# A change to a kernel

A Trainium2 kernel in Tile for eight cores. Each change is traced through the code before it is run; then its result is given, and at the end why.

## The inputs

From the reference program:

~~~python
kernel_name = 'mk_metaformer_d1_conv_nchw384_r2_16ce35'
~~~

The reference program's inputs, by name, type and shape, before any split over the cores:

~~~text
x: bfloat16 [16, 192, 32, 32]
L0_conv_temperature: bfloat16 [8, 1, 1]
L0_conv_qkv_w: bfloat16 [576, 192]
L0_conv_qkv_b: bfloat16 [576]
L0_conv_proj_w: bfloat16 [192, 192]
L0_conv_proj_b: bfloat16 [192]
L0_ffn_gate_w: bfloat16 [192, 4]
L0_ffn_gate_b: bfloat16 [4]
L0_ffn_w1: bfloat16 [4, 192, 768]
L0_ffn_b1: bfloat16 [4, 768]
L0_ffn_w2: bfloat16 [4, 768, 192]
L0_ffn_b2: bfloat16 [4, 192]
~~~

## The kernel

This version passes the check below. Parts that the changes do not touch are left out, as marked.

~~~python
import math
from concourse import bass, mybir
from concourse.masks import make_identity
BF = mybir.dt.bfloat16
F32 = mybir.dt.float32
I32 = mybir.dt.int32
ACT = mybir.ActivationFunctionType
OP = mybir.AluOpType
AX = mybir.AxisListType
ET = mybir.EngineType
def input_shard_spec():
    return {"x": (("core_a", "core_b", "hbm"), None, None, None)}
def kernel(tc, ins, outs):
# ... lines 14 to 18 left out
    PE, DVE, SC, POOL, SP = nc.tensor, nc.vector, nc.scalar, nc.gpsimd, nc.sync
    with (
        tc.sbuf_pool(name="const", bufs=1) as cp,
        tc.sbuf_pool(name="work", bufs=2) as wk,
        tc.sbuf_pool(name="small", bufs=4) as sm,
        tc.sbuf_pool(name="probs", bufs=6) as pp,
        tc.psum_pool(name="ps_s", bufs=3) as ps_s,
        tc.psum_pool(name="ps_o", bufs=1) as ps_o,
        tc.psum_pool(name="ps_m", bufs=1) as ps_m,
        tc.manual_schedule(engines={ET.PE, ET.Activation, ET.DVE, ET.Pool}),
    ):
# ... lines 30 to 59 left out
        wTp = cp.tile([96, 2, 2, 4, 32], BF, name="wTp")
        blk = cp.tile([128, 128], BF, name="blk")
        ones = cp.tile([96, 96], BF, name="ones")
        eps6 = cp.tile([96, 1], F32, name="eps6")
        make_identity(nc, ident[:])
        DVE.memset(ones[:], 1.0)
        DVE.memset(eps6[:], 1e-6)
        DVE.memset(wTp[:], 0.0)
        POOL.memset(blk[:], 0.0)
        for h in range(4):
# ... lines 70 to 76 stand in the diff
            return ps_m.tile(shape, dt, name=name, tag="m")
        def rsqrt(dst, src, shape, tag):
            y0 = sm.tile(shape, F32, name="y0", tag=tag + "y0", bufs=1)
            a = sm.tile(shape, F32, name="ra", tag=tag + "ra", bufs=1)
            y1 = sm.tile(shape, F32, name="y1", tag=tag + "y1", bufs=1)
            def guess():
                DVE.tensor_scalar(y0[:].bitcast(I32), src.bitcast(I32), -0.5, float(0x5F3759DF), OP.mult, OP.add)
            def it(cur, nxt):
                DVE.scalar_tensor_tensor(a[:], cur, -0.5, cur, OP.mult, OP.mult)
                DVE.tensor_tensor(a[:], a[:], src, OP.mult)
                DVE.scalar_tensor_tensor(nxt, a[:], 1.5, cur, OP.add, OP.mult)
            return [lambda: (guess(), it(y0[:], y1[:])), lambda: it(y1[:], dst)]
# ... lines 89 to 91 left out
        for i in range(8):
            PE.matmul(wps[:], warm[:, 0:128], warm[:], start=i == 0, stop=i == 7)
        def busy(n):
            for _ in range(n):
                PE.matmul(wps[:], warm[:, 0:128], warm[:], start=True, stop=True)
        wsum = sm.tile([96, 6], F32, name="wsum", bufs=1)
        wmean = sm.tile([96, 6], F32, name="wmean", bufs=1)
        wc = cp.tile([96, 6, 192], BF, name="wc")
        wT = cp.tile([96, 2, 576], BF, name="wT")
        def centre(ts, t0, n):
            DVE.tensor_reduce(wsum[:, t0 : t0 + n], wq[:, t0 : t0 + n, :], AX.X, OP.add)
            DVE.tensor_scalar(wmean[:, t0 : t0 + n], wsum[:, t0 : t0 + n], 1.0 / 192, None, OP.mult)
# ... lines 104 to 107 left out
        for cc in range(2):
            for i, t in enumerate((0, 2)):
                PE.transpose(psA[:, cc, i, :], wc[:, t, cc * 96 : (cc + 1) * 96], ident[0:96, 0:96])
# ... lines 111 to 119 left out
        for hf in range(2):
            sl = slice(hf * 512, hf * 512 + 512)
            s = ps_s.tile([96, 2, 512], F32, name="lnps", tag="s")
            for i, src in enumerate((xs[0], xsq)):
                for cc in range(2):
                    PE.matmul(s[:, i, :], ones[:], src[:, cc, sl], start=cc == 0, stop=cc == 1)
            st0.append(s)
        busy(10)
        m2 = [wk.tile([96, 512], F32, name="m2", tag="uqb") for _ in range(2)]
        var = [wk.tile([96, 512], F32, name="var", tag="urn") for _ in range(2)]
        rstd0 = [wk.tile([96, 512], BF, name="rstd0", tag="osb") for _ in range(2)]
# ... lines 131 to 156 left out
        flag = nc.values_load(
            tflagi[0:1, 0:1],
            engines=[ET.PE, ET.DVE],
            min_val=0,
            max_val=1,
            skip_runtime_bounds_check_because="the value is a comparison's 0 or 1",
# ... lines 163 to 165 left out
        sls = [slice(hf * 512, hf * 512 + 512) for hf in range(2)]
# ... lines 167 to 180 left out
        def unit_a(w, hf):
            sl = slice(hf * 512, hf * 512 + 512)
            s = ps_s.tile([128, 2, 512], F32, name="un", tag="s")
            for cc in range(2):
                PE.matmul(
                    s[:, 0, :],
                    wTp[:, cc, w, :, :].rearrange("p h d -> p (h d)"),
                    xn[:, cc, sl],
# ... lines 189 to 199 left out
        def unit_b(w, hf, u):
            s, sq, qb = u
            sl = slice(hf * 512, hf * 512 + 512)
            PE.matmul(s[:, 1, :], blk[:], sq[:], start=True, stop=True)
            rn = wk.tile([128, 512], F32, name="urn", tag="urn")
            SC.activation(rn[:], s[:, 1, :], ACT.Abs_reciprocal_sqrt)
            DVE.scalar_tensor_tensor(qkT[0][:, 2 * w, sl], rn[:], 1e12, qb[:], OP.min, OP.mult)
        def wt_prep(ts, dst):
            ps = ps_m.tile([96, 2, 2, 96], BF, name="wps", tag="m")
            for cc in range(2):
                for i, t in enumerate(ts):
                    PE.transpose(ps[:, cc, i, :], wc[:, t, cc * 96 : (cc + 1) * 96], ident[0:96, 0:96])
# ... lines 212 to 230 left out
        for b in range(2):
            POOL.memset(va[b][:, :, :, 24:32], 0.0)
            POOL.memset(va[b][:, :, :, 24:25], 1.0)
        qkn = cp.tile([128, 8, 4, 4, 32], BF, name="qkn")
        POOL.memset(qkn[:, :, :, :, 24:32], 0.0)
        POOL.memset(qkn[:, :, 2:4, :, 24:25], 1.0)
        sel4 = cp.tile([128, 4], BF, name="sel4")
        POOL.tensor_copy(sel4[:].unsqueeze(2), id24)
# ... lines 239 to 242 left out
        b1v = ins[f + "b1"].rearrange("e (j u q) -> u e j q", u=2, q=128)
# ... lines 244 to 255 left out
        POOL.memset(pb[:], 0.0)
        SP.dma_start(out=pb[24:25, :], in_=ins[p + "proj_b"][:].unsqueeze(0))
        bv = cp.tile([128, 2, 128], BF, name="bv")
        POOL.memset(bv[:], 0.0)
# ... lines 260 to 268 left out
        POOL.memset(gwb[:], 0.0)
        SP.dma_start(out=gwa[:], in_=ins[f + "gate_w"][0:128, :])
        SP.dma_start(out=gwb[0:63, :], in_=ins[f + "gate_w"][128:191, :])
        SP.dma_start(out=gwr[:], in_=ins[f + "gate_w"][191:192, :].broadcast_to([128, 4]))
        w2 = cp.tile([128, 4, 6, 192], BF, name="w2")
        for e in range(4):
            SP.dma_start(out=w2[:, e, :, :], in_=ins[f + "w2"][e].rearrange("(k p) c -> p k c", p=128))
        b2b = cp.tile([16, 4, 192], BF, name="b2b")
        POOL.memset(b2b[:], 0.0)
        for t in range(4):
            SP.dma_start(out=b2b[4 * t : 4 * t + 4, t, :], in_=ins[f + "b2"][:, :])
        aT = [cp.tile([128, 2, 512], BF, name=f"aT{k}") for k in range(2)]
        yt = cp.tile([128, 4, 384], BF, name="yt")
        POOL.memset(yt[:, :, 319:320], 1.0)
        POOL.memset(yt[:, :, 383:384], 1.0)
        yT = cp.tile([128, 3, 512], BF, name="yT")
        x1 = [cp.tile([128, 4, 192], F32, name=f"x1_{k}", tag=f"x1_{k % 3}") for k in range(4)]
        hT = {}
        gat = [cp.tile([128, 4, 4], F32, name=f"gat{k}") for k in range(4)]
        pw = cp.tile([128, 2, 192], BF, name="pw")
        gws = {}
        def prep_wt(ts, g):
            def go():
                for t in ts:
                    if t % 2:
                        DVE.tensor_scalar(wc[:, t, :], wq[:, t, :], wmean[:, t : t + 1], None, OP.subtract)
                ps = mis([96, 2, 2, 96], BF, "wps")
                for cc in range(2):
                    for i, t in enumerate(ts):
                        PE.transpose(ps[:, cc, i, :], wc[:, t, cc * 96 : (cc + 1) * 96], ident[0:96, 0:96])
                for cc in range(2):
                    dst = wT[:, cc, 0:384].rearrange("p (w g o) -> p w g o", w=2, g=2)[:, :, g, :]
                    DVE.tensor_copy(dst, ps[:, cc, :, :])
            return go
        def prep_offsets():
            for t in range(8):
                POOL.tensor_copy(qkn[:, t, 0:2, :, 24], tneg[:].rearrange("p (g h) -> p g h", g=2))
        def prep_proj():
            wpp = cp.tile([96, 2, 8, 32], BF, name="wpp")
            POOL.memset(wpp[:], 0.0)
            DVE.tensor_copy(wpp[:, :, :, 0:24], wp[:].rearrange("p t (h d) -> p t h d", d=24))
            ps = mis([128, 2, 192], BF, "wps")
            for g in range(2):
                for t in range(2):
                    PE.transpose(
# ... lines 314 to 318 left out
        def prep_bias():
            ps = mis([128, 192], F32, "wps")
            for g in range(2):
                PE.matmul(ps[:], bv[:, g, :], pw[:, g, :], start=g == 0, stop=g == 1)
            t = sm.tile([128, 192], F32, name="pbt", bufs=1)
            DVE.tensor_tensor(t[:], ps[:], pb[:], OP.add)
            DVE.tensor_tensor(pw[:, 0, :], pw[:, 0, :], t[:], OP.add)
        def prep_w1(e, u, i, eng):
            wr = wrow[:, e, :].rearrange("p (j u q) -> p u j q", u=2, q=128)
            sl = slice(64 * u, 64 * u + (63 if i == 2 else 64))
            eng.tensor_tensor(w1x[sl, i, e, :, :], w1x[sl, i, e, :, :], wr[sl, u, :, :], OP.subtract)
        def prep_gates():
            ga = sm.tile([128, 4], F32, name="ga", bufs=1)
# ... lines 332 to 336 left out
            gb = sm.tile([64, 4], F32, name="gb", bufs=1)
# ... lines 338 to 348 left out
            gws["a"], gws["al"], gws["b"] = hi, lo, bb
        class Qk:
            def __init__(self, b):
                self.b = b
                self.qk = cp.tile([128, 8, 4, 96], BF, name=f"qk{b}", tag="qk")
# ... lines 354 to 356 left out
                self.red = []
            def square(self):
                self.x2 = cp.tile([96, 2, 1024], BF, name=f"xsq{self.b}", tag="hT1")
                for h in range(2):
                    sl = slice(h * 512, (h + 1) * 512)
                    POOL.tensor_tensor(self.x2[:, :, sl], xs[1][:, :, sl], xs[1][:, :, sl], OP.mult)
            def stats(self):
                ps = mis([128, 8, 4], F32, "stps")
                for t in range(8):
                    sl = slice(t * 128, (t + 1) * 128)
                    for cc in range(2):
                        PE.matmul(ps[:, t, 0:2], xs[1][:, cc, sl], ones[:, 0:2], start=cc == 0, stop=cc == 1)
                    for cc in range(2):
                        PE.matmul(ps[:, t, 2:4], self.x2[:, cc, sl], ones[:, 0:2], start=cc == 0, stop=cc == 1)
                self.st = sm.tile([128, 8, 4], F32, name="stsb", bufs=1)
                DVE.tensor_copy(self.st[:], ps[:])
            def stats_items(self):
                v2 = sm.tile([128, 8], F32, name="v2")
                def go():
                    mu = sm.tile([128, 8], F32, name="mu")
                    DVE.tensor_scalar(mu[:], self.st[:, :, 0], 1.0 / 192, None, OP.mult)
                    mu2 = sm.tile([128, 8], F32, name="mu2")
                    DVE.tensor_tensor(mu2[:], mu[:], mu[:], OP.mult)
                    vr = sm.tile([128, 8], F32, name="vr")
                    DVE.scalar_tensor_tensor(vr[:], self.st[:, :, 2], 1.0 / 192, mu2[:], OP.mult, OP.subtract)
                    DVE.tensor_scalar(v2[:], vr[:], 0.0, 1e-6, OP.max, OP.add)
                return [go] + rsqrt(self.rstd[:], v2[:], [128, 8], "st")
            def part(self, ts, runs, gs):
                src = xn if self.b == 0 else xs[1]
                n, nt = len(range(4)[gs]), len(ts)
                ps = mis([128, nt, n, 96], F32, "qkps")
                for j, t in enumerate(ts):
                    sl = slice(t * 128, (t + 1) * 128)
                    i = 0
                    for g0, ng in runs:
                        for cc in range(2):
                            PE.matmul(
                                ps[:, j, i : i + ng, :],
                                src[:, cc, sl],
# ... lines 396 to 399 left out
                        i += ng
                bias = qkvb[:].rearrange("p (g c) -> p g c", g=4)[:, gs, :]
                for j, t in enumerate(ts):
                    dst = self.qk[:, t, gs, :]
                    if self.b == 0:
                        DVE.tensor_tensor(dst, ps[:, j, :, :], bias, OP.add)
                    else:
                        DVE.scalar_tensor_tensor(
                            dst, ps[:, j, :, :], self.rstd[:, t : t + 1], bias, OP.mult, OP.add
                        )
# ... lines 410 to 428 stand in the diff
                        if g < 2:
                            tb = tempf[:, 4 * g : 4 * g + 4].unsqueeze(1).broadcast_to([128, 4, 4])
# ... lines 431 to 437 stand in the diff
                        qkn[:, t, g, :, 0:24],
                        self.qk[:, t, g, :].rearrange("p (h d) -> p h d", d=24),
                        self.rn[:, g, t, :].unsqueeze(2).broadcast_to([128, 4, 24]),
                        OP.mult,
                    )
            def trans(self, j, gs):
                n = len(range(4)[gs])
                ps = mis([128, n, 512], BF, "tps")
                for i, g in enumerate(range(4)[gs]):
                    for t in range(4):
                        PE.transpose(
                            ps[:, i, t * 128 : (t + 1) * 128],
                            qkn[:, j * 4 + t, g, :, :].rearrange("p h d -> p (h d)"),
                            ident[:],
                        )
                DVE.tensor_copy(qkT[self.b][:, gs, j * 512 : (j + 1) * 512], ps[:])
            def v(self, ts):
                src = xn if self.b == 0 else xs[1]
                ps = mis([128, len(ts), 192], F32, "vps")
                for j, t in enumerate(ts):
                    sl = slice(t * 128, (t + 1) * 128)
                    for cc in range(2):
                        PE.matmul(ps[:, j, :], src[:, cc, sl], wT[:, cc, 384:576], start=cc == 0, stop=cc == 1)
                if self.b == 0:
                    DVE.tensor_copy(
                        va[0][:, ts[0] : ts[-1] + 1, :, 0:24], ps[:].rearrange("p t (h d) -> p t h d", d=24)
                    )
                    return
                for j, t in enumerate(ts):
                    i = ps[:, j, :].rearrange("p (h d) -> p h d", d=24)
# ... lines 468 to 486 stand in the diff
            with tc.If(flag != 0):
                for g in gs:
                    for hh in range(4):
                        h = 4 * g + hh
                        r = slice(32 * hh, 32 * hh + 24)
                        for nt in nts:
                            ps = ps_s.tile([128, 2, 512], F32, name="mps", tag="s")
                            for m in range(2):
                                PE.matmul(
# ... lines 496 to 502 left out
                            DVE.tensor_scalar(mxb[:, h, nt : nt + 1], mx[:, h, nt : nt + 1], -1.0, None, OP.mult)
                for g in gs:
                    for nt in nts:
                        sl = slice(nt * 128, (nt + 1) * 128)
                        em = wk.tile([128, 4, 32], BF, name="emx", tag="usq")
                        DVE.memset(em[:], 0.0)
                        DVE.tensor_copy(em[:, :, 24], mxb[:, 4 * g : 4 * g + 4, nt])
                        ps = ps_s.tile([128, 128], F32, name="eps", tag="s")
                        PE.matmul(ps[:], em[:].rearrange("p h d -> p (h d)"), ident[:], start=True, stop=True)
# ... lines 512 to 558 stand in the diff
            w = 4 // blk[2]
            for u in range(w):
                for h in range(4):
                    PE.matmul(
                        o[32 * h : 32 * h + 32, 0:n],
                        va[b][:, mt + u, g * 4 + h, :],
                        pts[h // 2][:, h % 2, u * n : u * n + n],
                        start=mt + u == 0,
                        stop=mt + u == 7,
                        skip_group_check=True,
                    )
            if mt + w == 8:
                osb = wk.tile([128, 512], BF, name="osb", tag="osb")
                DVE.tensor_copy(osb[:, 0:n], o[:, 0:n])
                done(osb)
        def flush(n=1):
            while pend and n:
                pv(*pend.pop(0))
                n -= 1
        def quad(b, blk, g, mt, st):
            s_, t0, nt = blk
            q0 = (s_ % 2) * 512 + t0 * 128
            n = nt * 128
            tiles = []
            for hp in range(2):
                s = ps_s.tile([128, 2, 512], F32, name="s", tag="s")
                keep(s[:, 0, :])
                for j in range(2):
                    r = slice(32 * (2 * hp + j), 32 * (2 * hp + j) + 25)
                    for u in range(4 // nt):
                        PE.matmul(
                            s[:, j, u * n : u * n + n],
                            qkT[b][r, 2 + g, (mt + u) * 128 : (mt + u + 1) * 128],
                            qkT[b][r, g, q0 : q0 + n],
                            start=True,
                            stop=True,
                            skip_group_check=True,
                        )
                tiles.append(s)
            pts = []
            for hp in range(2):
# ... lines 600 to 617 stand in the diff
            cell = {}
            def den():
                ps = mis([128, 4 * nt], F32, "dnps")
                for nt_ in range(nt):
                    PE.matmul(
                        ps[:, nt_ * 4 : nt_ * 4 + 4],
                        osb[:, nt_ * 128 : (nt_ + 1) * 128],
                        sel4[:],
                        start=True,
                        stop=True,
                    )
# ... lines 629 to 635 stand in the diff
                ps = mis([128, n], F32, "bcps")
                for t in range(nt):
                    PE.matmul(
                        ps[:, t * 128 : (t + 1) * 128],
                        cell["r"][:, t * 4 : t * 4 + 4, :].rearrange("p h d -> p (h d)"),
                        ident[:],
                        start=True,
                        stop=True,
                    )
                DVE.tensor_tensor(aT[s_ % 2][:, g, c0 : c0 + n], osb[:, 0:n], ps[:], OP.mult)
            return [(100, 1, den), (128 * nt, 1, mul)]
        def proj_items(blk):
            s_, t0, nt = blk
            b, nh = s_ // 2, s_ % 2
            id_ = f"{s_}{t0}"
            mv = cp.tile([128, nt, 2], F32, name=f"mv{id_}", tag=f"mv{nt}")
            rs = cp.tile([128, nt], F32, name=f"rsn{id_}", tag=f"rsn{nt}")
            a, y, xr = aT[s_ % 2], yt, x1[s_]
            def proj(t):
                ps = mis([128, 2, 192], F32, "pps")
                for j in range(2):
                    c0 = (t0 + t + j) * 128
                    sl = slice(c0, c0 + 128)
                    xl = slice(nh * 512 + c0, nh * 512 + c0 + 128)
                    for g in range(2):
                        PE.matmul(
                            ps[:, j, :], a[:, g, sl], pw[:, g, :], start=g == 0, stop=False, skip_group_check=True
                        )
                    for cc in range(2):
                        PE.matmul(
# ... lines 666 to 672 left out
                DVE.tensor_copy(xr[:, t0 + t : t0 + t + 2, :], ps[:])
                for j in range(2):
                    st = sm.tile([128, 6], F32, name="st")
                    DVE.bn_stats(st[:], ps[:, j, :])
                    DVE.bn_aggr(mv[:, t + j, :], st[:])
            ve = sm.tile([128, nt], F32, name="ve", tag=f"ve{nt}")
            def var_eps():
                DVE.tensor_scalar(ve[:], mv[:, :, 1], 1e-5, None, OP.add)
            def norm(t):
                for c0, d0, n in ((0, 0, 128), (128, 256, 63)):
                    DVE.tensor_scalar(
                        y[:, t0 + t, d0 : d0 + n],
                        xr[:, t0 + t, c0 : c0 + n],
                        mv[:, t, 0:1],
                        rs[:, t : t + 1],
# ... lines 688 to 690 left out
            def dup(t):
                t2 = slice(t0 + t, t0 + t + 2)
                POOL.tensor_copy(y[:, t2, 128:192], y[:, t2, 64:128])
                POOL.tensor_copy(y[:, t2, 192:256], y[:, t2, 0:64])
                POOL.tensor_copy(y[:, t2, 320:383], y[:, t2, 256:319])
            def tr(c0, n):
                ps = mis([128, n, nt * 128], BF, "trps")
                for cc in range(n):
                    for t in range(nt):
                        PE.transpose(
                            ps[:, cc, t * 128 : (t + 1) * 128],
                            y[:, t0 + t, (c0 + cc) * 128 : (c0 + cc + 1) * 128],
                            ident[:],
                        )
                DVE.tensor_copy(yT[:, c0 : c0 + n, t0 * 128 : (t0 + nt) * 128], ps[:])
            its = [(1000, 1 if t == 0 else 0, lambda t=t: proj(t)) for t in range(0, nt, 2)]
            for i, fn in enumerate([var_eps] + rsqrt(rs[:], ve[:], [128, nt], f"ln{nt}")):
                its.append((0, 1 if i in (0, 2) else 0, fn))
            for t in range(nt):
                its.append((0, 0, lambda t=t: norm(t)))
                if t % 2:
                    its.append((0, 0, lambda t=t: dup(t - 1)))
            if nt == 4:
                its += [(1000, 1, lambda: tr(0, 2)), (500, 0, lambda: tr(2, 1))]
            else:
                its += [(750, 1, lambda: tr(0, 3))]
            return its
        def gate_items(blk):
            s_, t0, nt = blk
            cell = {}
            gk = gat[s_]
            b3 = [128, nt, 4]
            def tmp(shape, name):
                return sm.tile(shape, F32, name=name, tag=f"{name}{nt}", bufs=2)
            def gates():
                ps = mis(b3, F32, "gps")
                for t in range(nt):
                    sl = slice((t0 + t) * 128, (t0 + t + 1) * 128)
                    PE.matmul(ps[:, t, :], yT[:, 0, sl], gws["a"][:], start=True, stop=False)
                    PE.matmul(ps[:, t, :], yT[:, 0, sl], gws["al"][:], start=False, stop=False)
                    PE.matmul(ps[:, t, :], yT[:, 2, sl], gws["b"][:], start=False, stop=True)
                gs = cell["s"] = tmp(b3, "gs")
                DVE.tensor_copy(gs[:], ps[:])
            def g1():
                gs = cell["s"]
                m1 = tmp([128, nt], "m1")
                DVE.tensor_reduce(m1[:], gs[:], AX.X, OP.max)
                sc = cell["c"] = tmp(b3, "sc")
                DVE.tensor_tensor(sc[:], gs[:], m1[:].unsqueeze(2).broadcast_to(b3), OP.subtract)
                ex = tmp(b3, "ex")
                POOL.tensor_tensor(
                    ex[:].rearrange("p t e -> p (t e)"),
                    econ[:, 0 : 4 * nt],
# ... lines 744 to 765 left out
            def g2b():
# ... lines 767 to 773 left out
                DVE.tensor_tensor(
                    gk[:, t0 : t0 + nt, :], em[:], rd[:].unsqueeze(2).broadcast_to(b3), OP.mult
                )
            def g3():
                gb = sm.tile([128, 4 * nt], BF, name="gb", tag=f"gb{nt}", bufs=2)
                DVE.tensor_copy(gb[:], gk[:, t0 : t0 + nt, :].rearrange("p t e -> p (t e)"))
                ps = mis([4 * nt, 128], BF, "gtps")
                PE.transpose(ps[:], gb[:], ident[:])
                gT = cell["t"] = cp.tile([16, 128], BF, name=f"gT{s_}{t0}", tag="gT")
                DVE.tensor_copy(gT[0 : 4 * nt, :], ps[:])
            def g4(h):
                ps = mis([128, 2, 192], F32, "gbps")
                for j in range(2):
                    PE.matmul(
                        ps[:, j, :],
                        cell["t"][0 : 4 * nt, :],
                        b2b[0 : 4 * nt, 2 * h + j, :],
                        start=True,
                        stop=True,
                    )
# ... lines 794 to 800 stand in the diff
            s_, t0, nt = blk
            n, c0 = nt * 128, t0 * 128
            if c == 0 and t0 == 0:
                hT[s_] = cp.tile([128, 24, 512], BF, name=f"hT_{s_}", tag=f"hT{s_ % 2}")
            s = ps_s.tile([128, 2, 512], F32, name="s", tag="s")
            w = 4 // nt
            for u in range(w):
                e, jp = (c * w + u) // 3, (c * w + u) % 3
                for i in range(3):
                    for j, r in enumerate((slice(0, 64), slice(64, 128))):
                        PE.matmul(
                            s[:, j, u * n : u * n + n],
                            w1x[r, i, e, jp, :],
                            yT[r, i, c0 : c0 + n],
                            start=i == 0,
                            stop=i == 2,
                        )
            dst = hT[s_][:, 2 * w * c : 2 * w * c + 2 * w, c0 : c0 + n]
            SC.activation(
                dst.rearrange("p (u j) q -> p j u q", j=2), s[:].rearrange("p j (u q) -> p j u q", u=w), ACT.Gelu
            )
        ots = {}
        def ffn2(blk, t, es):
            s_ = blk[0]
            if s_ not in ots:
                ots[s_] = cp.tile([128, 4, 192], BF, name=f"ot{s_}", tag="ot", bufs=2)
            ps = mis([128, len(es), 192], F32, "f2ps")
            sl = slice(t * 128, (t + 1) * 128)
            for i, e in enumerate(es):
                for q in range(6):
                    PE.matmul(ps[:, i, :], hT[s_][:, e * 6 + q, sl], w2[:, e, q, :], start=q == 0, stop=q == 5)
            for i, e in enumerate(es):
                dst = ots[s_][:, t, :] if e == 3 else x1[s_][:, t, :]
                DVE.scalar_tensor_tensor(
                    dst, ps[:, i, :], gat[s_][:, t, e : e + 1], x1[s_][:, t, :], OP.mult, OP.add
                )
        def fin(s_, t0, n):
            ps = mis([96, 2, n * 128], BF, "trps")
            for t in range(n):
                for cc in range(2):
                    PE.transpose(
                        ps[:, cc, t * 128 : (t + 1) * 128], ots[s_][:, t0 + t, cc * 96 : (cc + 1) * 96], ident[:]
                    )
            send(s_, ps, t0 * 128, n * 128)
        def ffn2_items(blk):
            s_, t0, nt = blk
            items = []
            for t in range(t0, t0 + nt):
                items += [(1150, 0, lambda t=t, e=e: ffn2(blk, t, (e, e + 1))) for e in (0, 2)]
                if t % 2:
                    items.append((500, 1, lambda t=t: fin(s_, t - 1, 2)))
            return items
        ov = out.rearrange("(r b) (c p) h w -> b p r c (h w)", b=2, p=96)
        def send(k, ps, c0, n):
            b, nh = k // 2, k % 2
            i = state["sent"] = state["sent"] + 1
            mine = cp.tile([96, 2, n], BF, name=f"mine{i}", tag=f"mine{i % 2}")
            every = cp.tile([96, 8, 2, n], BF, name=f"every{i}", tag=f"every{i % 2}")
            DVE.tensor_copy(mine[:], ps[:])
            with tc.collective(replica_groups=[list(range(8))], shared_outs=[every[:]], sems=1) as cc:
                (recv,) = cc.sems
                cc.remote_dma_broadcast_einops(every[:], mine[:], remote_sem=recv, repeat="R p c f -> S p R c f")
                cc.wait_inc(recv, 16, acquire=[every[:]])
            for c in range(2):
# ... lines 865 to 922 stand in the diff
                quad(b, blk, g, mt, st)
# ... lines 924 to 955 stand in the diff
~~~

## The check

Each version is built for the chip and then run in the instruction-level simulator with its race detector on. The run must end, and the outputs must be finite and agree with the reference within bounds. A version can fail by a data race, a semaphore race, a deadlock, NaN or inf, wrong values, a read of memory that it has not written, or a refusal by the build. The simulator fills memory that was never written with NaN and refuses most reads of bytes that still belong to an earlier tile. Tile gives a tile its slot at its first write; tiles of one tag take their slots in the order in which the code first writes them, while other ready work may be reordered; a deadlock over slots is found when the kernel is built.

## Change 1, to the kernel above

~~~diff
--- before.py
+++ after.py
@@ -70,7 +70,7 @@
             POOL.memset(blk[32 * h : 32 * h + 24, 32 * h : 32 * h + 32], 1.0)
         id24 = ident[:].rearrange("p (h d) -> p h d", d=32)[:, :, 24:25]
         POOL.tensor_copy(blk[:].rearrange("p (h d) -> p h d", d=32)[:, :, 24:25], id24)
-        state = {"due": 0, "set": [], "bank": "m", "open": False, "sent": -1}
+        state = {"due": 0, "set": [], "more": 0, "bank": "m", "open": False, "sent": -1}
         def mis(shape, dt, name):
             if state["bank"] == "s":
                 return ps_s.tile(shape, dt, name=name, tag="s")
@@ -410,19 +410,21 @@
                     sqt = wk.tile([128, n, 96], BF, name="sqt", tag="sqt", bufs=4)
                     POOL.tensor_tensor(sqt[:], dst, dst, OP.mult)
                     self.red.append((t, gs, sqt))
-            def reduce(self, left=0):
-                while len(self.red) > left:
-                    t, gs, sqt = self.red.pop(0)
+            def reduce(self, left=0, j=None):
+                red = [r for r in self.red if j is None or r[0] // 4 == j]
+                for r in red[: len(red) - left]:
+                    self.red.remove(r)
+                    t, gs, sqt = r
                     DVE.tensor_reduce(
                         self.n2[:, gs, t, :], sqt[:].rearrange("p g (h d) -> p g h d", d=24), AX.X, OP.add
                     )
             def norm_items(self, gs, t0):
                 n = len(range(4)[gs])
                 ts = slice(t0, t0 + 4)
-                nn = sm.tile([128, n, 4, 4], F32, name="nn", tag=f"nn{n}", bufs=1)
-                rs = sm.tile([128, n, 4, 4], F32, name="rs", tag=f"rs{n}", bufs=1)
+                nn = sm.tile([128, n, 4, 4], F32, name="nn", tag=f"nn{n}{t0}", bufs=1)
+                rs = sm.tile([128, n, 4, 4], F32, name="rs", tag=f"rs{n}{t0}", bufs=1)
                 def floor():
-                    self.reduce()
+                    self.reduce(0, t0 // 4)
                     DVE.tensor_scalar(nn[:], self.n2[:, gs, ts, :], 1e-24, None, OP.max)
                 def fin():
                     for i, g in enumerate(range(4)[gs]):
@@ -431,7 +433,7 @@
                             POOL.tensor_tensor(self.rn[:, g, ts, :], rs[:, i, :, :], tb, OP.mult)
                         else:
                             POOL.tensor_copy(self.rn[:, g, ts, :], rs[:, i, :, :])
-                return [floor] + rsqrt(rs[:], nn[:], [128, n, 4, 4], f"nr{n}") + [fin]
+                return [floor] + rsqrt(rs[:], nn[:], [128, n, 4, 4], f"nr{n}{t0}") + [fin]
             def scale(self, t, gs, eng):
                 for g in range(4)[gs]:
                     eng.tensor_tensor(
@@ -468,19 +470,19 @@
                     DVE.tensor_scalar(va[1][:, t, :, 0:24], i, self.rstd[:, t : t + 1], None, OP.mult)
             def job(self, runs, gs, j, trs, per):
                 n = len(range(4)[gs])
-                its = []
+                parts, its = [], []
                 for t in range(j * 4, j * 4 + 4, per):
                     def go(ts=tuple(range(t, t + per))):
                         self.part(ts, runs, gs)
                         self.reduce(2)
-                    its.append((110 * n * per, 0, go))
+                    parts.append((96 * n * per, 0, go))
                 for i, fn in enumerate(self.norm_items(gs, j * 4)):
                     its.append((0, 1 if i in (0, 2) else 0, fn))
                 for t in range(j * 4, j * 4 + 4):
                     its.append((0, 0, lambda t=t: self.scale(t, gs, POOL if t % 2 else DVE)))
                 for i, tr in enumerate(trs):
-                    its.append((300 * len(range(4)[tr]), 2 if i == 0 else 0, lambda tr=tr: self.trans(j, tr)))
-                return its
+                    its.append((512 * len(range(4)[tr]), 2 if i == 0 else 0, lambda tr=tr: self.trans(j, tr)))
+                return parts, its
         mx = cp.tile([128, 8, 8], F32, name="mx")
         mxb = cp.tile([128, 8, 8], BF, name="mxb")
         def fallback(b, gs, nts):
@@ -512,47 +514,61 @@
                         DVE.scalar_tensor_tensor(
                             qkT[b][:, g, sl], qkT[b][:, g, sl], m24n[:, 0:1], ps[:], OP.mult, OP.add
                         )
-        urgent, later, back = [], [], []
-        pend = []
-        fs = {"now": 0, "u": 0, "l": 0, "cols": 0}
+        back, pend = [], []
+        qs = {key: [] for key in ("proj", "gate", "a0", "a1", "b0", "b1", "stat", "part", "v", "prep", "ffn2")}
+        last = {key: 0 for key in qs}
+        fs = {"now": 0, "cols": 0}
         KEEP = 800
-        def ready_head(key):
-            lst = urgent if key == "u" else later
-            return lst[0] if lst and fs["now"] - fs[key] >= lst[0][1] else None
+        def head(key):
+            lst = qs[key]
+            return lst[0] if lst and fs["now"] - last[key] >= lst[0][1] else None
         def run(key):
-            c, gap, fn = (urgent if key == "u" else later).pop(0)
-            fs[key] = fs["now"]
+            c, gap, fn = qs[key].pop(0)
+            last[key] = fs["now"]
             fn()
         def free_items():
-            for key in ("u", "l"):
-                while ready_head(key) and ready_head(key)[0] == 0:
+            for key in qs:
+                while head(key) and head(key)[0] == 0:
                     run(key)
-        def slot(keys=("u", "l")):
+        def pick(most=9999):
+            for key in qs:
+                it = head(key)
+                if it and it[0] <= most:
+                    fs["cols"] += it[0]
+                    run(key)
+                    free_items()
+                    return True
+            return False
+        def slot(two=False):
             fs["now"] += 1
             if back:
                 back.pop(0)()
             free_items()
             fs["cols"] = 0
-            for key in keys:
-                if ready_head(key):
-                    fs["cols"] = ready_head(key)[0]
-                    run(key)
-                    free_items()
-                    break
+            pick()
+            if two:
+                state["bank"] = "s"
+                pick()
+                state["bank"] = "m"
         def keep(dst):
             n = min(512, KEEP - fs["cols"])
             if n > 0:
                 PE.matmul(dst[:, 0:n], warm[:, 0:128], warm[:, 0:n], start=True, stop=True, skip_group_check=True)
-            fs["cols"] = max(fs["cols"] + n, fs["cols"])
+                fs["cols"] += n
         banks_all = ["m", "s", "s", "s"]
-        def wide(fn):
-            banks_all.append(banks_all.pop(0))
-            state["bank"] = banks_all[-1]
-            fn()
-            state["bank"] = "m"
-        def drain(lst):
-            while lst:
-                wide(lst.pop(0)[2])
+        def wide(n=1):
+            for _ in range(n):
+                fs["now"] += 1
+                banks_all.append(banks_all.pop(0))
+                state["bank"] = banks_all[-1]
+                free_items()
+                pick()
+                state["bank"] = "m"
+        def left(keys):
+            return [it for key in keys for it in qs[key] if it[0]]
+        def finish(keys):
+            while any(qs[key] for key in keys):
+                wide()
         def pv(st, mt, pts):
             blk, b, g, o, done = st
             n = blk[2] * 128
@@ -600,18 +616,16 @@
                 pt = pp.tile([128, 2, 512], BF, name="pt", tag="pt")
                 SC.activation(pt[:], tiles[hp][:], ACT.Exp)
                 pts.append(pt)
+            two = False
             if state["due"]:
-                work = [it for it in later if it[0]]
-                n_due = max([i + 1 for i, it in enumerate(work) if it in state["set"]] + [0])
-                if n_due + sum(1 for it in urgent if it[0]) > state["due"]:
-                    slot()
+                two = len(left(state["set"])) + state["more"] > state["due"]
                 state["due"] -= 1
             if len(pend) >= 2:
                 flush()
             if mt == 0:
                 st[3] = ps_o.tile([128, 512], F32, name="o", tag="o")
             pend.append((st, mt, pts))
-            slot()
+            slot(two)
         def norm_items(blk, g, osb):
             s_, t0, nt = blk
             n, c0 = nt * 128, t0 * 128
@@ -629,7 +643,7 @@
                 r = sm.tile([128, 16], F32, name="rden")
                 DVE.reciprocal(r[:, 0 : 4 * nt], ps[:])
                 rb = cell["r"] = wk.tile([128, 16, 32], BF, name="rdenb", tag="rdenb")
-                (DVE if s_ == 3 else POOL).tensor_copy(
+                DVE.tensor_copy(
                     rb[:, 0 : 4 * nt, :], r[:, 0 : 4 * nt].unsqueeze(2).broadcast_to([128, 4 * nt, 32])
                 )
             def mul():
@@ -794,7 +808,13 @@
                 t2 = slice(t0 + 2 * h, t0 + 2 * h + 2)
                 DVE.tensor_tensor(x1[s_][:, t2, :], x1[s_][:, t2, :], ps[:], OP.add)
             its = [(150, 0, gates), (0, 1, g1), (0, 0, g1b), (0, 3, g2), (0, 0, g2b), (100, 1, g3)]
-            return its + [(400, 1 - h, lambda h=h: g4(h)) for h in range(nt // 2)]
+            its += [(400, 1 - h, lambda h=h: g4(h)) for h in range(nt // 2)]
+            return its + [(0, 0, lambda: half_done(blk))]
+        halves = {}
+        def half_done(blk):
+            halves[blk] = halves.get(blk, 0) + 1
+            if halves[blk] == 2:
+                qs["ffn2"].extend(ffn2_items(blk))
         econ = cp.tile([128, 16], F32, name="econ")
         DVE.memset(econ[:], math.e)
         def ffn1_chunk(blk, c):
@@ -865,58 +885,63 @@
                 SP.dma_start(out=ov[b, :, :, c, nh * 512 + c0 : nh * 512 + c0 + n], in_=every[:, :, c, :])
         q0, q1 = Qk(0), Qk(1)
         odd = slice(1, 4, 2)
-        vs = [(450, 0, lambda t=t: q0.v((t, t + 1))) for t in range(0, 8, 2)]
-        j0, j1 = (q0.job([(1, 1), (3, 1)], odd, j, [odd], 2) for j in range(2))
-        later += [vs[0], (350, 0, prep_wt((1, 3), 1)), (0, 0, prep_offsets), j0[0], vs[1], j0[1], vs[2]]
-        later += j0[2:4] + [j1[0], vs[3], j1[1]] + j0[4:-1] + j1[2:-1] + [j0[-1], j1[-1]]
-        b1_items = [(0, 0, q1.square), (350, 0, prep_wt((0, 2), 0)), (300, 1, prep_proj), (200, 1, prep_bias)]
-        b1_items += [(0, 0, prep_gates), (700, 1, q1.stats)] + [(0, 1, fn) for fn in q1.stats_items()]
+        def spawn(key, lst):
+            return (0, 0, lambda: qs[key].extend(lst))
+        def v_items(q):
+            return [(450, 0, lambda t=t: q.v((t, t + 1))) for t in range(0, 8, 2)]
+        jobs0 = [q0.job([(1, 1), (3, 1)], odd, j, [odd], 2) for j in range(2)]
+        qs["v"] += v_items(q0)
+        qs["part"] += [(300, 0, prep_wt((1, 3), 1)), (0, 0, prep_offsets)]
         for j in range(2):
-            jb = q1.job([(0, 4)], slice(0, 4), j, [slice(g, g + 1) for g in (2, 3, 0, 1)], 1)
-            b1_items += jb[:-8]
-            b1_items += [(450, 0, lambda t=t: q1.v((t, t + 1))) for t in range(j * 4, j * 4 + 4, 2)]
-            b1_items += jb[-8:]
+            qs["part"] += jobs0[j][0] + [spawn(f"a{j}", jobs0[j][1])]
+        jobs1 = [q1.job([(0, 4)], slice(0, 4), j, [slice(2, 4), slice(0, 2)], 1) for j in range(2)]
+        parts1 = []
+        for j in range(2):
+            parts1 += jobs1[j][0] + [spawn(f"b{j}", jobs1[j][1])]
+        def start_b1():
+            qs["stat"] += [(0, 0, q1.square), (300, 0, prep_wt((0, 2), 0)), (700, 2, q1.stats)]
+            qs["stat"] += [(0, 1, fn) for fn in q1.stats_items()] + [spawn("part", parts1), spawn("v", v_items(q1))]
+            qs["prep"] += [(400, 0, prep_proj), (400, 1, prep_bias), (0, 0, prep_gates)]
+            for e in range(4):
+                for u in range(2):
+                    for i in range(3):
+                        eng = POOL if (u + i) % 2 else DVE
+                        back.append(lambda e=e, u=u, i=i, eng=eng: prep_w1(e, u, i, eng))
         ready = []
         def after(blk, g):
             def done(osb):
-                urgent.extend(norm_items(blk, g, osb))
+                qs["proj"].extend(norm_items(blk, g, osb))
                 if g == 1:
-                    urgent.extend(proj_items(blk))
-                    urgent.append((0, 0, lambda: ready.append(blk)))
+                    qs["proj"].extend(proj_items(blk))
+                    qs["proj"].append((0, 0, lambda: ready.append(blk)))
             return done
         def ffn_block(blk):
-            urgent.extend(gate_items(blk))
+            qs["gate"].extend(gate_items(blk))
             for c in range(12):
                 ffn1_chunk(blk, c)
                 if c:
                     flush()
                     slot()
-            later.extend(ffn2_items(blk))
+            half_done(blk)
         blocks = [(0, 0, 4), (1, 0, 4), (2, 0, 4), (3, 0, 2), (3, 2, 2)]
         seq = [(0, 0), (1, 0), (0, 1), (1, 1), (2, 0), (2, 1), (3, 0), (3, 1), (4, 0), (4, 1)]
-        b0_items = list(later)
-        later += b1_items
-        for e in range(4):
-            for u in range(2):
-                for i in range(3):
-                    eng = POOL if (u + i) % 2 else DVE
-                    back.append(lambda e=e, u=u, i=i, eng=eng: prep_w1(e, u, i, eng))
-        def finish(lst):
-            while any(it in lst for it in later):
-                wide(later.pop(0)[2])
+        set0 = ("part", "a0", "a1", "v")
+        set1 = ("stat", "part", "v", "b0", "b1")
         for i, (k, g) in enumerate(seq):
             blk = blocks[k]
             s_, t0, nt = blk
             b = s_ // 2
             if i == 0:
                 fallback(0, (0,), range(8))
-                state["due"], state["set"] = 16, b0_items
+                state.update(due=16, set=set0, more=2)
+            elif i == 1:
+                start_b1()
             elif i == 2:
-                finish(b0_items)
+                finish(set0[1:3])
                 fallback(0, (1,), range(8))
-                state["due"], state["set"] = 16, b1_items
+                state.update(due=16, set=set1 + ("prep", "proj"), more=2)
             elif i == 4:
-                finish(b1_items)
+                finish(set1)
                 fallback(1, (0, 1), range(8))
             st = [blk, b, g, None, after(blk, g)]
             for mt in range(0, 8, 4 // nt):
@@ -924,32 +949,19 @@
                 if ready and ready[0][0] < 3 and not back and i >= 4:
                     ffn_block(ready.pop(0))
         flush(9)
-        if len(ready) and ready[0][0] < 3:
+        while ready[0][0] < 3:
             ffn_block(ready.pop(0))
         A, B = blocks[3:]
-        mid = gate_items(A)
+        qs["gate"].extend(gate_items(A))
         for c in range(6):
-            if urgent:
-                wide(urgent.pop(0)[2])
-            while urgent and not urgent[0][0]:
-                urgent.pop(0)[2]()
             ffn1_chunk(A, c)
-            if later:
-                wide(later.pop(0)[2])
-            elif mid:
-                wide(mid.pop(0)[2])
-        while urgent:
-            wide(urgent.pop(0)[2])
-            if mid:
-                wide(mid.pop(0)[2])
-        drain(later)
-        mid += ffn2_items(A) + gate_items(B)
+            wide(2)
+        half_done(A)
+        while B not in ready:
+            wide()
+        qs["gate"].extend(gate_items(B))
         for c in range(6):
             ffn1_chunk(B, c)
-            if mid:
-                wide(mid.pop(0)[2])
-            while mid and not mid[0][0]:
-                mid.pop(0)[2]()
-        drain(mid)
-        for it in ffn2_items(B):
-            wide(it[2])
+            wide(2)
+        half_done(B)
+        finish(qs)
~~~

### Trace

1. The hunks in order.
 - `state` gains `"more"`; no memory is touched.
 - `reduce` gains `j`. `norm_items` of `Qk` gets tags with `t0` for `nn`, `rs` and the three rsqrt tiles.
 - `job` returns `parts, its`, with new costs.
 - The lists `urgent` and `later` become a dict of eleven queues. `slot(two)` may run a second item with bank `"s"`, and `wide` and `finish` are rewritten.
 - `quad` computes `two` from `left(state["set"]) + state["more"]`.
 - The `rdenb` copy always goes to DVE.
 - `gate_items` ends with `half_done`, which queues `ffn2_items`.
 - The set-up puts `v_items(q0)` in `v` and the weight preparation and parts in `part`. q1's transposes become two pairs, and `start_b1` runs at i == 1.
 - The tail uses `wide(2)` and `finish(qs)`.

2. `reduce(left, j)`. Can `red[: len(red) - left]` go wrong when fewer than `left` entries exist? With one entry and left = 2 the slice is `red[:-1]`, which is empty. With none it is empty too. `self.red.remove(r)` meets earlier tuples with another `t`, so it removes the right one. The `sqt` tag has `bufs=4`. q0 adds two per part and keeps two, so at most four are live. This closes.

3. New tags in `norm_items`. A tile with n = 2 holds 2·4·4·4 = 128 bytes per partition, and one with n = 4 holds 256. The extra copies are five tiles of each, 1920 bytes before padding. Growth is small, and the total cannot be formed.

4. PSUM shapes. `trans` with `slice(2, 4)` takes `[128, 2, 512]` bf16, 2048 bytes, one bank. With bank `"s"` a `ps_s` slot is two banks. The pools come to 3·2 + 1 + 1 = 8 banks. Each queued item writes and evacuates its tile within one function, so the third `ps_s` slot is given back. No slot cycle appears here.

5. The `rdenb` copy on DVE reads SBUF `r` and writes SBUF `rb`. That operand is legal, and for s_ == 3 it already ran there.

6. The queue order is the dict order: `"proj", "gate", "a0", "a1", "b0", "b1", "stat", "part", "v", "prep", "ffn2"`. `pick` runs the first ready head and returns. So `part` always beats `v` while it has a ready head.

 Initially `part` holds `prep_wt` (300), `prep_offsets` (0), two parts of job 0, a spawn, two parts of job 1 and a spawn. `v` holds four items of 450. All of these have gap 0.

7. Does a slot take one item or two in the first trips? At the first quad `left(set0)` is 5 in `part` plus 4 in `v`, which is 9. With `more=2` the sum is 11, and `due=16`, so `two` is False. At the second quad it is 8 + 2 against 15, and at the third 7 + 2 against 14. Every one of these slots takes one costed item.

8. The first slots by hand:
 - Slot 1: `prep_wt((1, 3), 1)`, then the free `prep_offsets`.
 - Slot 2: job 0, t = 0, 1.
 - Slot 3: job 0, t = 2, 3, then the spawn of a0.
 - Slot 4: a0 floor and the first rsqrt step run free, then job 1, t = 4, 5.
 - Slot 5: a0 scales run free. The transpose has gap 2 and is not ready, so job 1, t = 6, 7 runs, then the spawn of a1.
 - Slot 6: the a0 transpose has 6 − 5 = 1 < 2, and `part` is empty. Here `q0.v((0, 1))` runs for the first time.
 - Slot 7: a0 transpose.
 - Slot 8: `q0.v((2, 3))`.

9. Who reads what `q0.v` writes, and when? `pv` has `va[b][:, mt + u, g * 4 + h, :]` as stationary operand, all 32 columns. `quad` does `if len(pend) >= 2: flush()`, then `pend.append(...)`, then `slot(two)`.
 - Quad 1 (mt = 0) leaves one entry and quad 2 leaves two.
 - Quad 3 (mt = 2) flushes the pv of mt = 0 before slot 3.

 At that point only slots 1 and 2 have run. Neither contains `q0.v`.

10. Is there another writer of `va[0][:, 0, :, 0:24]`? The printed set-up has `POOL.memset(va[b][:, :, :, 24:32], 0.0)` and the ones in column 24. Columns 0:24 are written by `va[0][:, ts[0] : ts[-1] + 1, :, 0:24]` inside `v`, called for q0 only from the `v` queue. Lines 212 to 230, left out, stand before those memsets; no printed line writes these columns earlier. `fallback` before i == 0 stands under `tc.If(flag != 0)`, and its printed lines do not write `va`.

11. Could the scheduler move the read behind the write? `tc.manual_schedule(engines={ET.PE, ET.Activation, ET.DVE, ET.Pool})` names PE and DVE, so their code order is kept. A dependency is traced from earlier accesses, so a later write of the same bytes is ordered after the read, not before it. The PE matmul therefore consumes columns 0:24 before any fill.

12. The old order as a check on the count. It began with `vs[0]`, then the weight preparation, `j0[0]`, `vs[1]`, `j0[1]`, `vs[2]`. `vs[0]` ran in slot 1, ahead of the pv in quad 3. `vs[1]` ran in slot 4, ahead of quad 5, which needs t = 2. `vs[2]` ran in slot 6, ahead of quad 7. Every deadline was met. The new order misses the first by three slots and repeats the miss: t = 2 is needed in quad 5 and written in slot 8.

13. What follows from the read? The tile is in the `const` pool and has its slot already from the memsets. Its columns 0:24 hold the simulator's NaN. The matmul multiplies them by finite exponentials, so `o` gets NaN in rows 32h to 32h + 23. `DVE.tensor_copy(osb[:, 0:n], o[:, 0:n])` takes them on to `aT` and the projection. The bytes do not belong to an earlier tile on the printed lines, so that refusal is not the one that applies.

14. The remaining places. The `qk` tag is shared by q0 and q1. q0's last scales run free in slot 7, and parts1 are spawned only after `start_b1` at i == 1, so the slot is released first in code order. `half_done` needs two calls per block: one comes from the last gate item and one after the ffn1 chunks. ffn2 therefore follows both `gat` and `hT`. `while B not in ready: wide()` advances `now` each time, so gaps expire.

15. Weighing. The slot tags, PSUM banks and queue spawns close on the printed lines. The order of `v` against `pv` does not, and it is met on every schedule since PE and DVE keep code order. The forecast is NaN entering the attention output of the first block, from value columns read before `q0.v` has filled them. The neighbouring description is a read of unwritten memory, but the NaN fill makes it appear as a NaN on the way.

Verdict before the run: it produces NaN or inf (chance of passing: 4 in 100).

### Result

The version read memory that it had not written, or went out of bounds.

~~~text
concourse.bass_interp.WorkerFailure: Worker process crashed during simulation: 1 (exit code 1), 2 (exit code 1), 3 (exit code 1), 4 (exit code 1), 5 (exit code 1), 6 (exit code 1), 7 (exit code 1), 8 (exit code 1)
Worker 1 raised RuntimeError: Attempt to read data for sbuf tensor va0_329 (id: 60) accessed memory that's partially uninitialized
(The other workers' errors are in this exception's `raised`, and on stderr.)
~~~

## Trying a fix

Step 9 found it: `va0_329` is `va[0]`, partly unwritten when the first `pv` precedes `q0.v((0, 1))`. Interleaving q0's items inside `part` restores each deadline. The same slip lets block 1's `tr` overwrite the single `yT` before block 0's last `ffn1_chunk`; holding `tr` mends that.

~~~diff
--- before.py
+++ after.py
@@ -515,5 +515,5 @@
                             qkT[b][:, g, sl], qkT[b][:, g, sl], m24n[:, 0:1], ps[:], OP.mult, OP.add
                         )
-        back, pend = [], []
+        back, pend, held = [], [], []
         qs = {key: [] for key in ("proj", "gate", "a0", "a1", "b0", "b1", "stat", "part", "v", "prep", "ffn2")}
         last = {key: 0 for key in qs}
@@ -522,4 +522,6 @@
         def head(key):
             lst = qs[key]
+            if lst and lst[0] in held and ready and ready[0][0] < 3:
+                return None
             return lst[0] if lst and fs["now"] - last[key] >= lst[0][1] else None
         def run(key):
@@ -729,4 +731,5 @@
             else:
                 its += [(750, 1, lambda: tr(0, 3))]
+            held.extend(its[-(nt // 2) :])
             return its
         def gate_items(blk):
@@ -891,8 +894,8 @@
             return [(450, 0, lambda t=t: q.v((t, t + 1))) for t in range(0, 8, 2)]
         jobs0 = [q0.job([(1, 1), (3, 1)], odd, j, [odd], 2) for j in range(2)]
-        qs["v"] += v_items(q0)
-        qs["part"] += [(300, 0, prep_wt((1, 3), 1)), (0, 0, prep_offsets)]
-        for j in range(2):
-            qs["part"] += jobs0[j][0] + [spawn(f"a{j}", jobs0[j][1])]
+        vs = v_items(q0)
+        qs["part"] += [vs[0], (300, 0, prep_wt((1, 3), 1)), (0, 0, prep_offsets)]
+        qs["part"] += [jobs0[0][0][0], vs[1], jobs0[0][0][1], spawn("a0", jobs0[0][1])]
+        qs["part"] += [vs[2], jobs0[1][0][0], vs[3], jobs0[1][0][1], spawn("a1", jobs0[1][1])]
         jobs1 = [q1.job([(0, 4)], slice(0, 4), j, [slice(2, 4), slice(0, 2)], 1) for j in range(2)]
         parts1 = []
@@ -923,4 +926,5 @@
                     flush()
                     slot()
+            ready.pop(0)
             half_done(blk)
         blocks = [(0, 0, 4), (1, 0, 4), (2, 0, 4), (3, 0, 2), (3, 2, 2)]
@@ -948,8 +952,11 @@
                 quad(b, blk, g, mt, st)
                 if ready and ready[0][0] < 3 and not back and i >= 4:
-                    ffn_block(ready.pop(0))
+                    ffn_block(ready[0])
         flush(9)
-        while ready[0][0] < 3:
-            ffn_block(ready.pop(0))
+        while not ready or ready[0][0] < 3:
+            if ready:
+                ffn_block(ready[0])
+            else:
+                wide()
         A, B = blocks[3:]
         qs["gate"].extend(gate_items(A))
~~~

The four `q0.v` items now run in slots 1, 4, 6 and 8, each before its `pv`. Job 1's last part falls in slot 13, so q0's scales still precede q1's first `qk` write, and `prep_bias` precedes the first `proj`. Holding `tr` while a block below 3 is ready keeps `yT` intact and needs no memory. The risk is slot reuse of `hT`, `x1` or `osb` later in the queues, or an SBUF total that cannot be formed. Chance of passing: 77 in 100.

The patched version passed the check.

The run confirms that the refused read of `va0_329` is gone and nothing else in the check fails; the patched version was not run on a chip. The patch cures the order. The hold on `tr` was not tested alone, so the `yT` fault stays a count from the code. It gives up q0's separate `v` queue and an overlap of `tr` with `ffn_block`. `prep_bias` still precedes the first `proj` by slot counts alone; a guard could go there.

## Why change 1 failed

A write that stands after a read of the same bytes waits for that read and cannot feed it. The slots alone decided which came first, and before the change `vs[0]` headed `later` and ran in slot 1. A chip would multiply whatever those bytes hold into the output, so harm is expected; not run.

The trace in hindsight. The cause was reached, the kind of failure was not. Steps 8 and 9 decided it, and both recount correctly.

Step 13 is false in "The matmul multiplies them by finite exponentials, so `o` gets NaN in rows 32h to 32h + 23" and in carrying the NaN on to `aT`: the simulator stopped at the read. Its last sentence is true, since the bytes belonged to no earlier tile; what the step missed is that this matmul's read of unwritten bytes is refused as well. Step 15 is false in "the NaN fill makes it appear as a NaN on the way", for the same reason.

Step 12 is false in "misses the first by three slots": the flush stands before slot 3, so slot 2 is the last in time and slot 6 is four late.

Step 10 leaned on left-out lines 212 to 230; the result shows they do not fill all of `va[0]`. Step 14 did not follow `yT`, one tile for every block, once `proj` and `gate` were separate queues. That fault was counted from the code in the try; no run has shown it.

To carry over. When work items move from one ordered list to prioritised queues, write down the slot in which each producer first runs and the quad in which its first reader is flushed, and forecast a matmul's read of a never-written sbuf slice as a refused read in this simulator.
